# A change to a kernel

A Trainium2 kernel in raw Bass. Each change is traced through the code before it is run; then its result is given, and at the end why.

## The inputs

The reference program's inputs, by name, type and shape:

~~~text
x: float32 [4, 256, 256]
ctx_512: float32 [4, 256, 64]
L0_attn_W_DKV_w: float32 [64, 256]
L0_attn_W_DKV_b: float32 [64]
L0_attn_W_UK_w: float32 [2048, 64]
L0_attn_W_UK_b: float32 [2048]
L0_attn_W_UV_w: float32 [2048, 64]
L0_attn_W_UV_b: float32 [2048]
L0_attn_W_KR_w: float32 [64, 128]
L0_attn_W_KR_b: float32 [64]
L0_attn_W_DQ_w: float32 [192, 256]
L0_attn_W_DQ_b: float32 [192]
L0_attn_W_UQ_w: float32 [2048, 192]
L0_attn_W_UQ_b: float32 [2048]
L0_attn_W_QR_w: float32 [64, 128]
L0_attn_W_QR_b: float32 [64]
L0_attn_W_O_w: float32 [256, 2048]
L0_attn_W_O_b: float32 [256]
L0_xattn_W_k: float32 [64, 64]
L0_xattn_b_k: float32 [64]
L0_xattn_ln_gamma: float32 [256]
L0_xattn_ln_beta: float32 [256]
L0_ffn_w_router: float32 [256]
L0_ffn_wq: float32 [256, 2048]
L0_ffn_bq: float32 [2048]
L0_ffn_wk: float32 [256, 1024]
L0_ffn_bk: float32 [1024]
L0_ffn_wv: float32 [256, 1024]
L0_ffn_bv: float32 [1024]
L0_ffn_wo: float32 [2048, 256]
L0_ffn_w_gate: float32 [256, 1024]
L0_ffn_w_up: float32 [256, 1024]
L0_ffn_w_down: float32 [1024, 256]
L0_ffn_ln1_w: float32 [256]
L0_ffn_ln2_w: float32 [256]
L1_attn_w_qkv: float32 [768, 256]
L1_attn_b_qkv: float32 [768]
L1_attn_w_out: float32 [256, 256]
L1_attn_b_out: float32 [256]
L1_xattn_Wq: float32 [256, 256]
L1_xattn_Wkv_expand: float32 [512, 64]
L1_xattn_Wout: float32 [256, 256]
L1_ffn_gate_weight: float32 [28, 256]
L1_ffn_w_gate: float32 [28, 256, 176]
L1_ffn_w_up: float32 [28, 256, 176]
L1_ffn_w_down: float32 [28, 176, 256]
~~~

## The kernel

This version passes the check below. Parts that the changes do not touch are left out, as marked.

~~~python
from contextlib import ExitStack
import numpy as np
import concourse.bass as bass
# ... lines 4 to 9 stand in the diff
NEG = -1.0e30
NCH = 39
class Queue:
# ... lines 13 to 18 stand in the diff
    def wait(self, toks):
        need = {}
        for s, v in toks:
            if self.seen.get(s.name, 0) < v:
                need[s.name] = (s, max(v, need.get(s.name, (s, 0))[1]))
        for s, v in need.values():
            self.seen[s.name] = v
            self.ops.append(lambda e, s=s, v=v: e.wait_ge(s, v))
    def add(self, fn, toks=(), inc=True):
# ... lines 28 to 33 stand in the diff
        else:
            self.ops.append(fn)
        return (self.sem, self.n)
    def now(self):
        return (self.sem, self.n)
# ... lines 39 to 44 stand in the diff
        self.n = 0
    def load(self, q, out, in_, toks=()):
        q.wait(toks)
        self.n += 16
        q.ops.append(lambda e: e.dma_start(out, in_).then_inc(self.sem, 16))
        return (self.sem, self.n)
    def all(self):
        return (self.sem, self.n)
def tt(q, out, a, b, op, w=()):
    return q.add(lambda e: e.tensor_tensor(out, a, b, op), w)
def tsc(q, out, a, s1, s2, op0, op1=None, w=()):
    if op1 is None:
        return q.add(lambda e: e.tensor_scalar(out, a, s1, None, op0), w)
    return q.add(lambda e: e.tensor_scalar(out, a, s1, s2, op0, op1), w)
def stt(q, out, a, s, b, op0, op1, w=()):
    return q.add(lambda e: e.scalar_tensor_tensor(out=out, in0=a, scalar=s, in1=b, op0=op0, op1=op1), w)
def red(q, out, a, op, w=()):
    return q.add(lambda e: e.tensor_reduce(out, a, X, op), w)
def cp(q, out, a, w=()):
    return q.add(lambda e: e.tensor_copy(out, a), w)
def rec(q, out, a, w=()):
    return q.add(lambda e: e.reciprocal(out, a), w)
def act(q, out, a, func, w=(), bias=0.0, scale=1.0, accum=None):
    if accum is not None:
        return q.add(lambda e: e.activation(out, a, func, bias=bias, scale=scale, accum_out=accum), w)
    return q.add(lambda e: e.activation(out, a, func, bias=bias, scale=scale), w)
# ... lines 71 to 76 stand in the diff
def program(nc, D, out, debug=None):
    ctx = ExitStack()
    with ctx:
        def sb(name, shape, dt=F32):
            return ctx.enter_context(nc.sbuf_tensor(name, shape, dt))
        def sem(name):
            return ctx.enter_context(nc.semaphore(name))
        PE, V, A, G, SP = [Queue(sem("q_" + n), n == "pool") for n in ("pe", "dve", "act", "pool", "sp")]
        B = [ctx.enter_context(nc.psum_tensor(f"B{i}", [128, 512], F32)) for i in range(8)]
        free = [[] for _ in range(8)]
        x = sb("x", [128, 8, 256])
        xh = sb("xh", [128, 8, 256])
        xT = sb("xT", [128, 2, 1024])
        ctxT = sb("ctxT", [65, 1024])
        ident = sb("ident", [128, 128])
        utri = sb("utri", [128, 128])
        iota1 = sb("iota1", [128, 128])
        identb = sb("identb", [128, 128], BF16)
        negm = sb("negm", [128, 4, 128], BF16)
        ones = sb("ones", [128, 128])
        zb = sb("zb", [1, 512], BF16)
# ... lines 98 to 103 stand in the diff
            n = int(np.prod(shape))
            v = R[0:parts, off:off + n]
            if len(shape) == 2:
                v = v.rearrange("p (a b) -> p a b", b=shape[1])
            elif len(shape) == 3:
                v = v.rearrange("p (a b c) -> p a b c", b=shape[1], c=shape[2])
            return v
        class Carve:
            def __init__(self, R, size, at=0):
                self.R, self.size, self.at = R, size, at
            def __call__(self, *shape, parts=128):
                v = view(self.R, self.at, *shape, parts=parts)
                self.at += int(np.prod(shape))
                assert self.at <= self.size, self.at
                return v
        dsems = {}
        def load(group, out_, name, q=None, w=()):
            if group not in dsems:
                dsems[group] = DmaSem(sem("d_" + group))
# ... lines 123 to 129 stand in the diff
                    dsems["dbg"] = DmaSem(sem("d_dbg"))
                t = dsems["dbg"].load(SP, D["dbg"][n], x[:, :, :], toks)
                V.wait([t])
        def barrier():
            toks = [q.now() for q in (PE, V, A, G)]
            for q in (PE, V, A, G, SP):
                q.wait(toks)
            for f in free:
                f.clear()
        c1 = Carve(R1, 9248)
        wuq, wuk, wuv, wot = c1(16, 193), c1(16, 65), c1(16, 64), c1(16, 256)
# ... lines 141 to 169 left out
        bqkv = sb("bqkv", [128, 4096])
        fwo = sb("fwo", [128, 16, 256])
        fgu = sb("fgu", [128, 2, 2048])
        fwd = sb("fwd", [128, 8, 256])
# ... lines 174 to 179 left out
        fg = fgu[:, :, :].rearrange("p a b -> p (a b)")
        w1q = fg[:, 0:1536].rearrange("p (a b) -> p a b", a=2)
        b1q = fg[:, 1536:2304]
        w1o = fg[:, 2304:2816].rearrange("p (a b) -> p a b", a=2)
        b1o = fg[:, 2816:3072]
        xq = sb("xq", [128, 2, 4, 128])
        xk = sb("xk", [64, 4, 128])
        xv = fg[0:64, 3584:3840]
        xo = fg[:, 3072:3584].rearrange("p (a b) -> p a b", a=2)
        gt = sb("gt", [128, 2, 28])
        selm = bqkv[0:84, 0:NCH * 64].bitcast(BF16)
# ... lines 191 to 196 left out
        t_zb = G.add(lambda e: e.memset(zb[:, :], 0.0))
        def ln(t, w, eps=1e-5):
            a = V.add(lambda e: e.bn_stats(st[:, t, :], x[:, t, :]), w)
            a = V.add(lambda e: e.bn_aggr(mv[:, t, :], st[:, t, :]), [a])
            a = tsc(V, rs[:, t:t + 1], mv[:, t, 1:2], eps, None, ALU.add, w=[a])
            a = tt(G, rs[:, t:t + 1], rs[:, t:t + 1], mh[:, 0:1], ALU.pow, [a, t_mh])
            return tsc(V, xh[:, t, :], x[:, t, :], mv[:, t, 0:1], rs[:, t:t + 1], ALU.subtract, ALU.mult, [a])
        def xpose(t, w, bank, eng=None):
            for c in range(2):
                a = tr(PE, B[bank][:, c * 128:(c + 1) * 128], xh[:, t, c * 128:(c + 1) * 128], ident[:, :],
                       list(w) + free[bank] + [got("c")], inc=(c == 1))
            src = B[bank][:, 0:256].rearrange("p (c n) -> p c n", c=2)
            dst = xT[:, :, t * 128:(t + 1) * 128]
            if eng is V:
                a = cp(V, dst, src, [a])
            else:
                a = acopy(A, dst, src, [a])
            free[bank] = [a]
            return a
        c2 = Carve(R2, 13120)
# ... lines 217 to 227 left out
        O = [tail(2, 128) for _ in range(2)]
# ... lines 229 to 234 left out
        SA = float(128) ** -0.5
# ... lines 236 to 242 left out
        for hf in range(2):
# ... lines 244 to 264 left out
        free[5] = [b]
# ... lines 266 to 293 left out
        free[2] = [t_bo]
# ... lines 295 to 300 left out
        free[3] = [t_ts]
# ... lines 302 to 340 left out
        def T(j):
            s = j % 2
            for hh in range(2):
# ... lines 344 to 351 left out
                src = B[bk][:, :].rearrange("p (k q) -> p k q", k=2)
# ... lines 353 to 358 left out
        def PV(j):
# ... lines 360 to 369 left out
            src = B[5][:, 0:260].rearrange("p (g c) -> p g c", g=4)
            a = rec(V, rc[s], src[:, :, 64], [a])
            w = [a] + ([OTr_t[j - 2]] if j >= 2 else [])
            dst = O[s].rearrange("p q (h c) -> p (q h) c", h=2)
# ... lines 374 to 386 left out
        def OP(j):
            b, p = divmod(j, 8)
# ... lines 389 to 391 left out
            for qc in range(2):
                a = mm(PE, B[7][:, qc * 256:qc * 256 + 256], OT[s][:, qc * 128:qc * 128 + 128], U[:, p, :],
                       False, p == 7, [OT_t[j], t_U], qc == 1)
            OP_t[j] = a
            if p == 7:
                xv_ = x[:, 2 * b:2 * b + 2, :]
# ... lines 398 to 403 stand in the diff
                S(j)
            if 1 <= j <= NP:
                T(j - 1)
            if j + 1 < NP:
                QP(j + 1)
# ... lines 409 to 414 left out
        barrier()
        dump(0)
        c2 = Carve(R2, 13120)
# ... lines 418 to 425 left out
        for hf in range(2):
# ... lines 427 to 433 left out
        free[2] = [t_kvn]
# ... lines 435 to 439 left out
        for b in range(4):
# ... lines 441 to 447 left out
            for ic in range(2):
                a2 = mm(PE, B[bk][:, ic * 256:ic * 256 + 256], oX[s][:, ic * 128:ic * 128 + 128],
# ... lines 450 to 468 left out
        barrier()
        dump(1)
        c2 = Carve(R2, 13120)
# ... lines 472 to 487 left out
        SelT = sb("SelT", [128, 8, 128])
# ... lines 489 to 520 left out
        a2 = mm(PE, B[2][:, 4:8], ones[:, :], mT[:, 0, :], False, True, (), True)
# ... lines 522 to 535 left out
        free[3], free[4] = [t_x], [t_cs]
# ... lines 537 to 539 left out
        for hf in range(2):
# ... lines 541 to 574 left out
        for i, (eng, h0, nh) in enumerate(((V, 16, 4), (G, 20, 4), (V, 0, 4), (G, 4, 4), (V, 8, 4), (V, 12, 4))):
# ... lines 576 to 589 left out
        for i, h0 in enumerate([16, 20, 0, 4, 8, 12]):
# ... lines 591 to 597 left out
        SF = float(128) ** -0.5
# ... lines 599 to 642 left out
        for hf in range(2):
# ... lines 644 to 651 left out
            gp = B[2 + 2 * hf][:, :]
            up = B[3 + 2 * hf][:, :]
            th = view(R2, 4096 + hf * 512, 512)
# ... lines 655 to 659 left out
        for nm, dst in (("w1q", w1q), ("b1q", b1q), ("w1o", w1o), ("b1o", b1o), ("xv", xv), ("xo", xo)):
            load("m", dst, nm, SP, list(gu_t.values()))
        for m in range(8):
            a = mm(PE, B[6][:, 0:256], hT[:, m, :], fwd[:, m, :], m == 0, m == 7, [t_hT[m // 4]] + free[6], m == 7)
        a2 = tt(V, xs1, xs1, xs, ALU.subtract, [t_h, t_x1])
        a = tt(V, xs1, B[6][:, 0:256], xs1, ALU.add, [a, a2])
        a = tsc(V, xs1, xs1, sm[:, 2:3], None, ALU.mult, w=[a, t_gate])
        for b in range(4):
            bk = (0, 2)[b % 2]
            for c in range(2):
                a2 = mm(PE, B[bk][:, c * 256:c * 256 + 256], SelT[:, 2 * b + c, :], xs1, True, True,
                        [a, t_selT] + free[bk], c == 1)
            xv_ = x[:, 2 * b:2 * b + 2, :]
            a3 = tt(V, xv_, B[bk][:, :].rearrange("p (q n) -> p q n", q=2), xv_, ALU.add, [a2])
            free[bk] = [a3]
# ... lines 675 to 786 stand in the diff
                    for k in range(2):
                        m = mm(PE, B[7][:, cc * 256:cc * 256 + 256], xq[:, k, c, :], xT[:, k, bs],
                               k == 0, k == 1, [a, got("l")] + free[7], k == 1 and cc == 1)
# ... lines 790 to 823 stand in the diff
            m = i % 4
            w = [a] + ([xP[i - 4]] if i >= 4 else [])
            red(V, mxx[m][:, 0:1], B[bk][:, 0:128], ALU.max, w)
            a = red(V, mxx[m][:, 1:2], B[bk][:, 128:384], ALU.max)
            a = tsc(V, mxx[m][:, 2:4], mxx[m][:, 0:2], -SX, None, ALU.mult, w=[a])
            w = [a] + ([xT_t[i - 4]] if i >= 4 else [])
            act(A, Px[m][:, 0, :], B[bk][:, 0:128], ACT.Exp, w, bias=mxx[m][:, 2:3], scale=SX)
            a = act(A, Px[m][:, 1:3, :].rearrange("p a b -> p (a b)"), B[bk][:, 128:384], ACT.Exp, (),
# ... lines 832 to 1024 stand in the diff
        SP.wait([q.now() for q in (PE, V, A, G)])
        block = ctx.enter_context(nc.Block())
        @block.sync
        def _(e):
            SP.play(e)
# ... lines 1030 to 1041 left out
def lay(inp):
# ... lines 1043 to 1103 left out
    d["selm"] = e.reshape(84, NCH * 128).astype(bf)
    w = np.zeros((NCH * 128, 768), f)
    for u, nm in enumerate(("L1_ffn_w_gate", "L1_ffn_w_up")):
        a = i[nm].transpose(0, 2, 1).reshape(4928, 2, 128)
        full = np.zeros((NCH * 128, 2, 128), f)
        full[0:4928] = a
        full = full.reshape(NCH, 128, 2, 128).transpose(0, 3, 2, 1)
        w.reshape(NCH, 128, 6, 128)[:, :, u, :] = full[:, :, 0]
        w.reshape(NCH, 128, 6, 128)[:, :, 2 + u, :] = full[:, :, 1]
# ... lines 1113 to 1118 stand in the diff
    from concourse.bass_utils import run_bass_kernel_spmd as _run
    nc = _bacc.Bacc("TRN2", target_bir_lowering=False, num_devices=1)
    arrays, D = {}, {}
    for name, a in lay(inputs).items():
# ... lines 1123 to 1130 stand in the diff
    r = _run(nc, [arrays], core_ids=[0])
    if DEBUG:
        return r.results[0]["out_0"], r.results[0]["dbg"]
    return r.results[0]["out_0"]
~~~

## The check

Each version is built for the chip and then run in the instruction-level simulator with its race detector on. The run must end, and the outputs must be finite and agree with the reference within bounds. A version can fail by a data race, a semaphore race, a deadlock, NaN or inf, wrong values, a read of memory that it has not written, or a refusal by the build. The simulator fills memory that was never written with NaN and refuses most reads of bytes that still belong to an earlier tile.

## Change 1, to the kernel above

~~~diff
--- before.py
+++ after.py
@@ -4,6 +4,7 @@
 from concourse import mybir
 F32 = mybir.dt.float32
 BF16 = mybir.dt.bfloat16
+F32R = mybir.dt.float32r
 ALU = mybir.AluOpType
 ACT = mybir.ActivationFunctionType
 X = mybir.AxisListType.X
@@ -13,6 +14,7 @@
     def __init__(self, sem, chain=False):
         self.sem = sem
         self.n = 0
+        self.k = 0
         self.ops = []
         self.seen = {}
         self.chain = chain
@@ -28,6 +30,7 @@
         self.wait(toks)
         if self.chain and self.n:
             self.wait([self.now()])
+        self.k += 1
         if inc:
             self.n += 1
             self.ops.append(lambda e, fn=fn: fn(e).then_inc(self.sem, 1))
@@ -39,6 +42,7 @@
     def play(self, e):
         for f in self.ops:
             f(e)
+MARKS = []
 class DmaSem:
     def __init__(self, sem):
         self.sem = sem
@@ -71,6 +75,7 @@
 def acopy(q, out, a, w=()):
     return q.add(lambda e: e.activation(out, a, ACT.Copy), w)
 def mm(q, out, l, r, start, stop, w=(), inc=False):
+    q.k += l.dtype == F32
     return q.add(lambda e: e.matmul(out, l, r, start=start, stop=stop, skip_group_check=True), w, inc)
 def tr(q, out, a, ident, w=(), inc=False):
     return q.add(lambda e: e.transpose(out, a, ident), w, inc)
@@ -98,6 +103,7 @@
         st = sb("st", [128, 8, 6])
         mv = sb("mv", [128, 8, 2])
         rs = sb("rs", [128, 8])
+        r1_base = (nc.sbuf_base + 31) // 32 * 32
         R1 = sb("R1", [128, 9248])
         R2 = sb("R2", [128, 13120])
         def view(R, off, *shape, parts=128):
@@ -123,7 +129,10 @@
             return dsems[group].load(q or SP, out_, D[name], w)
         def got(group):
             return dsems[group].all()
+        def mark(name):
+            MARKS.append((name, {"pe": PE.k, "dve": V.k}))
         def dump(n):
+            mark(f"stage {n}")
             if debug:
                 toks = [q.now() for q in (PE, V, A, G)]
                 if "dbg" not in dsems:
@@ -398,6 +407,7 @@
                 a = tt(V, xv_, B[7][:, :].rearrange("p (q n) -> p q n", q=2), xv_, ALU.add, [a])
                 free[7] = [a]
                 x1_t[b] = a
+        mark("A setup")
         QP(0)
         for j in range(NP + 4):
             if j < NP:
@@ -675,112 +685,183 @@
         barrier()
         dump(2)
         load("lb", selm, "selm")
-        c1 = Carve(R1, 9248)
-        pr = [c1(4096) for _ in range(2)]
+        r1_at = r1_base
+        def over_r1(name, *shape):
+            nonlocal r1_at
+            t = nc.alloc_sbuf_tensor_at(name, [128, *shape], F32R, offset=r1_at)
+            r1_at += 4 * int(np.prod(shape))
+            assert r1_at <= r1_base + 4 * 9248
+            return t
+        xTh = over_r1("xTh", 2, 512)
+        xTl = over_r1("xTl", 2, 512)
+        hh_ = [over_r1(f"hh{i}", 512) for i in range(3)]
+        hl_ = [over_r1(f"hl{i}", 512) for i in range(3)]
+        uh_ = [over_r1(f"uh{i}", 512) for i in range(2)]
+        ul_ = [over_r1(f"ul{i}", 512) for i in range(2)]
+        dh_ = [over_r1(f"dh{i}", 256) for i in range(4)]
+        dl_ = [over_r1(f"dl{i}", 256) for i in range(4)]
         c2 = Carve(R2, 13120)
-        q1 = [c2(768) for _ in range(2)]
-        Sx = [c2(256) for _ in range(2)]
+        fwo_ = fwo[:, :, :].rearrange("p a b -> p (a b)")
+        fwd_ = fwd[:, :, :].rearrange("p a b -> p (a b)")
+        pr = fwo_
+        bq = Carve(bqkv, 4096, 2496)
+        q1 = [bq(768) for _ in range(2)]
+        sT = Carve(SelT[:, :, :].rearrange("p a b -> p (a b)"), 1024)
+        Sx = [sT(256) for _ in range(2)]
+        oa = [sT(256) for _ in range(2)]
         ms = [c2(16) for _ in range(2)]
-        oa = [c2(256) for _ in range(2)]
         oaT = [c2(2, 128) for _ in range(2)]
-        oT_t, l1_t = {}, {}
-        pend = {}
-        def bc(ap, shape):
-            return ap.to_broadcast(shape)
+        zin = [c2(2, 256) for _ in range(2)]
+        wsem = DmaSem(sem("d_scrw"))
+        zsem = DmaSem(sem("d_scrr"))
+        w_t, z_t, zt_t, op_t, oT_t, l1_t, prr = {}, {}, {}, {}, {}, {}, {}
         V.wait([got("m")])
         def l1a_proj(t):
             a = ln(t, [])
-            a = xpose(t, [a], 0 + t % 2)
+            a = xpose(t, [a], 0)
             s = t % 2
             xs_ = [xT[:, k, t * 128:t * 128 + 128] for k in range(2)]
             for k in range(2):
-                mm(PE, B[2 + 2 * s][:, :], xs_[k], w1q[:, k, 0:512], k == 0, k == 1, [a, got("m")] + free[2 + 2 * s])
+                b = mm(PE, B[0][:, :], xs_[k], w1q[:, k, 0:512], k == 0, k == 1, [a, got("m")] + free[0], k == 1)
+            w = [l1_t[t - 2]] if t - 2 in l1_t else []
+            free[0] = [tt(V, q1[s][:, 0:512], B[0][:, :], b1q[:, 0:512], ALU.add, [b] + w)]
             for k in range(2):
-                a = mm(PE, B[3 + 2 * s][:, 0:256], xs_[k], w1q[:, k, 512:768], k == 0, k == 1, free[3 + 2 * s], k == 1)
-            w = [a] + ([l1_t[t - 2]] if t >= 2 else [])
-            a1 = tt(V, q1[s][:, 0:512], B[2 + 2 * s][:, :], b1q[:, 0:512], ALU.add, w)
-            a2 = tt(V, q1[s][:, 512:768], B[3 + 2 * s][:, 0:256], b1q[:, 512:768], ALU.add, w)
-            free[2 + 2 * s] = [a1]
-            free[3 + 2 * s] = [a2]
-            pend[t] = a2
-        def l1a_attn(t):
+                b = mm(PE, B[1][:, 0:256], xs_[k], w1q[:, k, 512:768], k == 0, k == 1, free[1], k == 1)
+            b = tt(V, q1[s][:, 512:768], B[1][:, 0:256], b1q[:, 512:768], ALU.add, [b])
+            free[1] = [b]
+            return b
+        def l1a_attn(t, pool, ready):
             s = t % 2
-            a2 = pend[t]
-            qv = q1[s][:, 0:256].rearrange("p (h o d) -> p h o d", o=1, d=16)
-            kv_ = q1[s][:, 256:512].rearrange("p (o g d) -> p o g d", o=1, d=16)
-            vv = q1[s][:, 512:768].rearrange("p (o g d) -> p o d g", o=1, d=16)
-            pv4 = pr[s].rearrange("p (h g d) -> p h g d", g=16, d=16)
-            a = tt(V, pv4, bc(qv, [128, 16, 16, 16]), bc(kv_, [128, 16, 16, 16]), ALU.mult, [a2])
+            q3 = q1[s][:, 0:256].rearrange("p (h o d) -> p h o d", o=1, d=16)
+            k3 = q1[s][:, 256:512].rearrange("p (o g d) -> p o g d", o=1, d=16).to_broadcast([128, 4, 16, 16])
+            sh = [128, 4, 16, 16]
+            reds = []
+            engs = [G, V, G, V] if pool else [V] * 4
+            mt = []
+            for i in range(4):
+                pv4 = pr[:, i * 1024:(i + 1) * 1024].rearrange("p (h g d) -> p h g d", g=16, d=16)
+                mt.append(tt(engs[i], pv4, q3[:, 4 * i:4 * i + 4].to_broadcast(sh), k3, ALU.mult, [ready] + prr.get(i, [])))
+                if not pool:
+                    yield
+            for i in ((1, 3, 0, 2) if pool else range(4)):
+                pv4 = pr[:, i * 1024:(i + 1) * 1024].rearrange("p (h g d) -> p h g d", g=16, d=16)
+                Sv = Sx[s][:, i * 64:i * 64 + 64].rearrange("p (h g) -> p h g", g=16)
+                a = red(V, Sv, pv4, ALU.add, [mt[i]])
+                prr[i] = [a]
+                yield
             Sv = Sx[s].rearrange("p (h g) -> p h g", g=16)
-            a = red(V, Sv, pv4, ALU.add, [a])
             a = red(V, ms[s], Sv, ALU.max, [a])
             msb = ms[s].rearrange("p (h o) -> p h o", o=1).to_broadcast([128, 16, 16])
             a = tt(V, Sv, Sv, msb, ALU.subtract, [a])
             a = act(A, Sx[s], Sx[s], ACT.Exp, [a], scale=1.0 / 16.0)
+            yield
             a = red(V, ms[s], Sv, ALU.add, [a])
             a = rec(V, ms[s], ms[s], [a])
             a = tt(V, Sv, Sv, msb, ALU.mult, [a])
-            P4 = Sx[s].rearrange("p (h o g) -> p h o g", o=1, g=16)
-            a = tt(V, pv4, bc(P4, [128, 16, 16, 16]), bc(vv, [128, 16, 16, 16]), ALU.mult, [a])
-            a = red(V, oa[s].rearrange("p (h d) -> p h d", d=16), pv4, ALU.add,
-                    [a] + ([oT_t[t - 2]] if t >= 2 else []))
-            l1_t[t] = a
+            yield
+            tP = a
+            mt = []
+            if pool:
+                for i in range(4):
+                    Pg = Sx[s].rearrange("p (h g o) -> p g h o", g=16, o=1)[:, 4 * i:4 * i + 4].to_broadcast(sh)
+                    vg = q1[s][:, 512 + 64 * i:512 + 64 * i + 64].rearrange("p (g o d) -> p g o d", o=1, d=16).to_broadcast(sh)
+                    pv4 = pr[:, i * 1024:(i + 1) * 1024].rearrange("p (g h d) -> p g h d", h=16, d=16)
+                    mt.append(tt(engs[i], pv4, Pg, vg, ALU.mult, [tP] + prr[i]))
+                n = 0
+                for i in (1, 0, 3, 2):
+                    for g in range(4):
+                        a = mm(PE, B[0][:, 0:256], ident[:, :], pr[:, i * 1024 + g * 256:i * 1024 + g * 256 + 256],
+                               n == 0, n == 15, [mt[i]] + free[0], g == 3)
+                        n += 1
+                    prr[i] = [a]
+                a = acopy(A, oa[s], B[0][:, 0:256], [a] + ([oT_t[t - 2]] if t - 2 in oT_t else []))
+                free[0] = [a]
+                l1_t[t] = a
+                yield
+            else:
+                for i in range(4):
+                    P4 = Sx[s][:, i * 64:i * 64 + 64].rearrange("p (h o g) -> p h o g", o=1, g=16).to_broadcast(sh)
+                    vd = q1[s][:, 512:768].rearrange("p (o g d) -> p o d g", o=1, d=16).to_broadcast(sh)
+                    pv4 = pr[:, i * 1024:(i + 1) * 1024].rearrange("p (h d g) -> p h d g", g=16, d=16)
+                    mt.append(tt(V, pv4, P4, vd, ALU.mult, [tP] + prr[i]))
+                    yield
+                for i in range(4):
+                    pv4 = pr[:, i * 1024:(i + 1) * 1024].rearrange("p (h d g) -> p h d g", g=16, d=16)
+                    a = red(V, oa[s][:, i * 64:i * 64 + 64].rearrange("p (h d) -> p h d", d=16), pv4, ALU.add,
+                            [mt[i]] + ([oT_t[t - 2]] if t - 2 in oT_t else []))
+                    prr[i] = [a]
+                    yield
+                l1_t[t] = a
             b, c = divmod(t, 2)
             dst = D["scr"][b, :, c * 128:c * 128 + 128, :].rearrange("h n d -> n h d")
             w_t[t] = wsem.load(SP, dst, oa[s].rearrange("p (h d) -> p h d", d=16), [a])
             oT_t[t] = w_t[t]
             if c == 1:
                 src = D["scr"][b].rearrange("(q h) (m l) d -> (h m) q (l d)", q=2, l=16)
-                z_t[b] = zsem.load(A, zin[b % 2], src, [w_t[t - 1], w_t[t]] + ([zt_t[b - 2]] if b >= 2 else []))
+                z_t[b] = zsem.load(SP, zin[b % 2], src, [w_t[t - 1], w_t[t]] + ([zt_t[b - 2]] if b >= 2 else []))
         def l1a_out(b):
             for q in range(2):
                 t = 2 * b + q
                 for c in range(2):
-                    m = tr(PE, B[6][:, c * 128:c * 128 + 128], zin[b % 2][:, q, c * 128:c * 128 + 128], ident[:, :],
-                           [z_t[b]] + free[6], c == 1)
+                    m = tr(PE, B[1][:, c * 128:c * 128 + 128], zin[b % 2][:, q, c * 128:c * 128 + 128], ident[:, :],
+                           [z_t[b]] + free[1], c == 1)
                 zt_t[b] = m
-                m = acopy(A, oaT[q], B[6][:, 0:256].rearrange("p (c n) -> p c n", c=2), [m] + ([op_t[q]] if b else []))
-                free[6] = [m]
+                m = acopy(A, oaT[q], B[1][:, 0:256].rearrange("p (c n) -> p c n", c=2), [m] + ([op_t[q]] if b else []))
+                free[1] = [m]
                 for k in range(2):
-                    m = mm(PE, B[7][:, 0:256], oaT[q][:, k, :], w1o[:, k, :], k == 0, k == 1, [m] + free[7], k == 1)
+                    m = mm(PE, B[1][:, 256:512], oaT[q][:, k, :], w1o[:, k, :], k == 0, k == 1, [m] + free[1], k == 1)
                 op_t[q] = m
-                m = tt(V, x[:, t, :], B[7][:, 0:256], x[:, t, :], ALU.add, [m])
-                free[7] = [m]
-                tt(V, x[:, t, :], x[:, t, :], b1o, ALU.add, [m])
-        wsem = DmaSem(sem("d_scrw"))
-        zsem = DmaSem(sem("d_scrr"))
-        zin = [c2(2, 256) for _ in range(2)]
-        w_t, z_t, zt_t, op_t = {}, {}, {}, {}
-        l1a_proj(0)
-        for t in range(8):
-            if t < 7:
-                l1a_proj(t + 1)
-            l1a_attn(t)
-            if t % 2 == 0 and t:
-                l1a_out(t // 2 - 1)
-        l1a_out(3)
-        barrier()
-        dump(3)
-        c2 = Carve(R2, 13120)
+                m = tt(V, x[:, t, :], B[1][:, 256:512], x[:, t, :], ALU.add, [m])
+                free[1] = [m]
+                x3_t[t] = tt(V, x[:, t, :], x[:, t, :], b1o, ALU.add, [m])
+                yield
+        x3_t = {}
+        def l1a(tiles, pool):
+            ready = l1a_proj(tiles[0])
+            yield
+            for t in tiles:
+                nxt = ready
+                if t + 1 in tiles:
+                    nxt = l1a_proj(t + 1)
+                    yield
+                yield from l1a_attn(t, pool, ready)
+                ready = nxt
+                if t % 2 == 0 and t != tiles[0]:
+                    yield from l1a_out(t // 2 - 1)
+            for _ in range(3):
+                yield
+            yield from l1a_out(tiles[-1] // 2)
         qT_ = [c2(4, 256) for _ in range(2)]
         kT_ = [c2(4, 256) for _ in range(2)]
         va = [c2(2, 16, 17) for _ in range(2)]
         Px = [c2(3, 128) for _ in range(4)]
         PTx = [c2(3, 128) for _ in range(4)]
-        Ox = [c2(2, 256) for _ in range(2)]
-        OTx = [c2(2, 256) for _ in range(2)]
+        OxT = c2(4, 256)
+        Ox = view(fwd_, 0, 2, 256)
+        OTx = view(fwd_, 512, 2, 256)
         mxx = [c2(4) for _ in range(4)]
         rcx = c2(2, 16)
         t_v1 = [G.add(lambda e, s=s: e.memset(va[s][:, :, :, 16:17], 1.0)) for s in range(2)][-1]
+        t_ox = G.add(lambda e: e.memset(OxT, 0.0))
+        negx3 = sb("negx3", [128, 3, 128], BF16)
+        G.add(lambda e: e.memset(negx3[:, 1, :], 0.0))
+        G.add(lambda e: e.tensor_copy(negx3[:, 0, :], negm[:, 0, :]), [got("kb")])
+        t_ng = G.add(lambda e: e.tensor_copy(negx3[:, 2, :], negm[:, 0, :]))
+        negx = negx3[:, :, :]
         pre = {}
+        last_S, last_PV, ox_t, on_t, ot_t = {}, {}, {}, {}, {}
+        xP, xT_t, xPT, xPV = {}, {}, {}, {}
+        SX = 0.25
+        x4_t = {}
         def l1x_pre(b):
             s = b % 2
             for t in (2 * b, 2 * b + 1):
-                a = ln(t, [])
+                a = ln(t, [x3_t[t]])
                 a = xpose(t, [a], 6, V)
             bs = slice(b * 256, b * 256 + 256)
             w = [last_S[b - 2]] if b >= 2 else []
             toks = []
+            yield
             for g in range(2):
                 for cc in range(2):
                     c = 2 * g + cc
@@ -790,34 +871,33 @@
                 m = acopy(A, qT_[s][:, 2 * g:2 * g + 2, :], B[7][:, :].rearrange("p (c n) -> p c n", c=2), [m] + w)
                 free[7] = [m]
                 toks.append(m)
+                yield
                 for cc in range(2):
                     m = mm(PE, B[6][:, cc * 256:cc * 256 + 256], xk[:, 2 * g + cc, :], ctxT[0:64, bs], True, True,
                            free[6], cc == 1)
                 m = cp(V, kT_[s][:, 2 * g:2 * g + 2, :], B[6][:, :].rearrange("p (c n) -> p c n", c=2), [m] + w)
                 free[6] = [m]
                 toks.append(m)
+                yield
             w = [last_PV[b - 2]] if b >= 2 else []
             for c in range(2):
-                m = mm(PE, B[7][:, c * 256:c * 256 + 256], ctxT[0:64, (2 * b + c) * 128:(2 * b + c) * 128 + 128], xv[:, :],
+                m = mm(PE, B[7][:, c * 256:c * 256 + 256], ctxT[0:64, (2 * b + c) * 128:(2 * b + c) * 128 + 128], xv,
                        True, True, free[7], c == 1)
             for c in range(2):
                 m2 = acopy(A, va[s][:, c, :, 0:16], B[7][:, c * 256:c * 256 + 256].rearrange("p (h d) -> p h d", d=16),
                            [m, t_v1] + w)
             free[7] = [m2]
             pre[b] = toks + [m2]
-        last_S, last_PV = {}, {}
-        xS, xP, xT_t, xPT, xPV, xN = {}, {}, {}, {}, {}, {}
-        SX = 0.25
-        NH = 64
-        def xs_step(i):
-            b, h = divmod(i, 16)
+            yield
+        def xs_step(b, h):
+            i = b * 16 + h
             s = b % 2
             c, j = divmod(h, 4)
-            bk = (0, 1, 2)[i % 3]
+            bk = 2 + i % 2
             r = slice(32 * j, 32 * j + 32)
             Q = qT_[s][r, c, :]
             Kk = kT_[s][r, c, :]
-            mm(PE, B[bk][:, 0:384], identb[:, :], negx, True, False, pre[b] + free[bk])
+            mm(PE, B[bk][:, 0:384], identb[:, :], negx, True, False, pre[b] + free[bk] + [t_ng])
             mm(PE, B[bk][:, 0:128], Q[:, 0:128], Kk[:, 0:128], False, True)
             a = mm(PE, B[bk][:, 128:384], Q[:, 128:256], Kk[:, 0:256], False, True, (), True)
             last_S[b] = a
@@ -832,193 +912,262 @@
                     bias=mxx[m][:, 3:4], scale=SX)
             free[bk] = [a]
             xP[i] = a
-        def xt_step(i):
+        def xt_step(b, h):
+            i = b * 16 + h
             m = i % 4
-            bk = 3
             for c in range(3):
-                a = tr(PE, B[bk][:, c * 128:c * 128 + 128], Px[m][:, c, :], ident[:, :], [xP[i]] + free[bk], c == 2)
+                a = tr(PE, B[4][:, c * 128:c * 128 + 128], Px[m][:, c, :], ident[:, :], [xP[i]] + free[4], c == 2)
             xT_t[i] = a
             w = [a] + ([xPV[i - 4]] if i >= 4 else [])
-            a = (cp if i % 3 == 0 else acopy)((V if i % 3 == 0 else A), PTx[m], B[bk][:, 0:384].rearrange("p (c n) -> p c n", c=3), w)
-            free[bk] = [a]
+            a = acopy(A, PTx[m], B[4][:, 0:384].rearrange("p (c n) -> p c n", c=3), w)
+            free[4] = [a]
             xPT[i] = a
-        def xpv_step(i):
-            b, h = divmod(i, 16)
+        def xpv_step(b, h):
+            i = b * 16 + h
             s = b % 2
             m = i % 4
-            w = [xPT[i]]
-            mm(PE, B[4][:, h * 17:h * 17 + 17], PTx[m][:, 0, :], va[s][:, 0, h, :], True, True, w + free[4])
-            mm(PE, B[5][:, h * 17:h * 17 + 17], PTx[m][:, 1, :], va[s][:, 0, h, :], True, False, w + free[5])
-            a = mm(PE, B[5][:, h * 17:h * 17 + 17], PTx[m][:, 2, :], va[s][:, 1, h, :], False, True, (), True)
+            c, j = divmod(h, 4)
+            o = B[5][32 * j:32 * j + 17, 0:256]
+            mm(PE, o, va[s][:, 0, h, :], PTx[m][:, 0:2, :], True, False, [xPT[i]] + free[5])
+            a = mm(PE, o[:, 128:256], va[s][:, 1, h, :], PTx[m][:, 2, :], False, True, (), True)
             xPV[i] = a
             last_PV[b] = a
+            for_rows = slice(32 * j, 32 * j + 17)
+            a = cp(V, OxT[for_rows, c, :], o, [a, t_ox] + ([ox_t[b - 1]] if b - 1 in ox_t else []))
+            free[5] = [a]
+            ot_t[b] = a
         def x_end(b):
-            s = b % 2
             for qc in range(2):
-                src = B[4 + qc][:, 0:272].rearrange("p (h d) -> p h d", d=17)
-                a = rec(V, rcx[:, qc, :], src[:, :, 16], [last_PV[b]])
-                a = tt(V, Ox[s][:, qc, :].rearrange("p (h d) -> p h d", d=16), src[:, :, 0:16],
+                for c in range(4):
+                    m = tr(PE, B[6][:, c * 128:c * 128 + 128], OxT[:, c, qc * 128:qc * 128 + 128], ident[:, :],
+                           [ot_t[b]] + free[6], c == 3)
+                if qc == 1:
+                    ox_t[b] = m
+                src = B[6][:, :].rearrange("p (h d) -> p h d", d=32)
+                a = rec(V, rcx[:, qc, :], src[:, :, 16], [m])
+                a = tt(V, Ox[:, qc, :].rearrange("p (h d) -> p h d", d=16), src[:, :, 0:16],
                        rcx[:, qc, :].rearrange("p (h o) -> p h o", o=1).to_broadcast([128, 16, 16]), ALU.mult,
-                       [a] + ([xN[b - 2]] if b >= 2 else []))
-                free[4 + qc] = [a]
+                       [a] + ([on_t[b - 1]] if b - 1 in on_t else []))
+                free[6] = [a]
+            yield
             for c in range(2):
                 for qc in range(2):
-                    m = tr(PE, B[6][:, c * 256 + qc * 128:c * 256 + qc * 128 + 128], Ox[s][:, qc, c * 128:c * 128 + 128],
+                    m = tr(PE, B[6][:, c * 256 + qc * 128:c * 256 + qc * 128 + 128], Ox[:, qc, c * 128:c * 128 + 128],
                            ident[:, :], [a] + free[6], c == 1 and qc == 1)
-            xN[b] = m
-            m = acopy(A, OTx[s], B[6][:, :].rearrange("p (c n) -> p c n", c=2), [m])
+            on_t[b] = m
+            m = acopy(A, OTx, B[6][:, :].rearrange("p (c n) -> p c n", c=2), [m] + ([x4_pe[b - 1]] if b - 1 in x4_pe else []))
             free[6] = [m]
             for qc in range(2):
                 for k in range(2):
-                    a = mm(PE, B[7][:, qc * 256:qc * 256 + 256], OTx[s][:, k, qc * 128:qc * 128 + 128], xo[:, k, :],
+                    a = mm(PE, B[7][:, qc * 256:qc * 256 + 256], OTx[:, k, qc * 128:qc * 128 + 128], xo[:, k, :],
                            k == 0, k == 1, [m] + free[7], k == 1 and qc == 1)
+            x4_pe[b] = a
             xv_ = x[:, 2 * b:2 * b + 2, :]
             a = tt(V, xv_, B[7][:, :].rearrange("p (q n) -> p q n", q=2), xv_, ALU.add, [a])
             free[7] = [a]
-        negx = negm[:, 0:3, :]
-        negx3 = sb("negx3", [128, 3, 128], BF16)
-        a = G.add(lambda e: e.memset(negx3[:, 1, :], 0.0))
-        G.add(lambda e: e.tensor_copy(negx3[:, 0, :], negm[:, 0, :]), [got("kb")])
-        t_ng = G.add(lambda e: e.tensor_copy(negx3[:, 2, :], negm[:, 0, :]))
-        negx = negx3[:, :, :]
-        PE.wait([t_ng])
-        l1x_pre(0)
-        for i in range(NH + 3):
-            if i < NH:
-                xs_step(i)
-                if i % 16 == 8 and i // 16 < 3:
-                    l1x_pre(i // 16 + 1)
-            if 2 <= i <= NH + 1:
-                xt_step(i - 2)
-            if i >= 3:
-                xpv_step(i - 3)
-                if (i - 3) % 16 == 15:
-                    x_end((i - 3) // 16)
-        barrier()
-        dump(4)
-        c2 = Carve(R2, 13120)
+            x4_t[b] = a
+            yield
+        x4_pe = {}
+        def l1x(b0, first_pre=True):
+            if first_pre:
+                yield from l1x_pre(b0)
+            late = []
+            heads = [(b, h) for b in (b0, b0 + 1) for h in range(16)]
+            extra_ = []
+            for i in range(len(heads) + 4):
+                if i < len(heads):
+                    xs_step(*heads[i])
+                    if i == 6:
+                        extra_.append(l1x_pre(b0 + 1))
+                if 2 <= i <= len(heads) + 1:
+                    xt_step(*heads[i - 2])
+                if i >= 4:
+                    xpv_step(*heads[i - 4])
+                    if heads[i - 4][1] == 15:
+                        b = heads[i - 4][0]
+                        extra_.append(x_end(b))
+                        if b == b0:
+                            extra_.append(router(2 * b, 2 * b + 1))
+                if extra_ and next(extra_[0], "end") == "end":
+                    extra_.pop(0)
+                yield
+            for g in extra_:
+                yield from g
+            yield from router(2 * b0 + 2, 2 * b0 + 3)
+        xTm = xT
         p30 = [c2(30) for _ in range(2)]
         r30 = [c2(30) for _ in range(2)]
         m8b = [c2(8) for _ in range(2)]
         rr = [c2(4) for _ in range(2)]
-        NR = 3
-        ring = [c2(768) for _ in range(NR)]
-        thb = [c2(512) for _ in range(2)]
-        hb = [c2(512) for _ in range(4)]
-        yo = [c2(512) for _ in range(2)]
+        cwr = [c2(28) for _ in range(2)]
         cwp = [sb(f"cwp{i}", [128, 3, 28], BF16) for i in range(2)]
-        cwr = [c2(28) for _ in range(2)]
-        cwT = sb("cwT", [84, 1024], BF16)
-        BT = ctx.enter_context(nc.psum_tensor("BT", [128, 512], BF16)) if False else None
+        cwT = fg[0:84, 3840:4096].bitcast(BF16)
         for i in range(2):
             G.add(lambda e, i=i: e.memset(p30[i][:, 28:29], 2.0))
             t_pad = G.add(lambda e, i=i: e.memset(p30[i][:, 29:30], 3.0))
+        cw_t, cwc_t, xs_t = {}, {}, {}
+        moe_last = []
+        def router(*tiles):
+            for t in tiles:
+                s = t % 2
+                bk = 6 + s
+                hs = slice((t % 4) * 128, (t % 4) * 128 + 128)
+                a = ln(t, [x4_t[t // 2]])
+                for c in range(2):
+                    a2 = tr(PE, B[bk][:, c * 128:c * 128 + 128], xh[:, t, c * 128:c * 128 + 128], ident[:, :],
+                            [a] + free[bk], c == 1)
+                src = B[bk][:, 0:256].rearrange("p (c n) -> p c n", c=2)
+                f = acopy(A, xT[:, :, t * 128:t * 128 + 128], src, [a2])
+                h_ = acopy(A, xTh[:, :, hs], src, moe_last)
+                l_ = tt(V, xTl[:, :, hs], src, xTh[:, :, hs], ALU.subtract, [h_])
+                free[bk] = [h_, l_]
+                xs_t[t] = l_
+                yield
+                for k in range(2):
+                    a = mm(PE, B[bk][:, 256:284], xT[:, k, t * 128:t * 128 + 128], gt[:, k, :], k == 0, k == 1,
+                           [f, l_] + free[bk], k == 1)
+                lg = B[bk][:, 256:284]
+                a = V.add(lambda e, s=s, lg=lg: e.tensor_reduce(rr[s][:, 0:1], lg, X, ALU.max, negate=True), [a])
+                a = act(A, p30[s][:, 0:28], lg, ACT.Exp, [a, t_pad], bias=rr[s][:, 0:1], accum=rr[s][:, 1:2])
+                free[bk] = [a]
+                yield
+                a = rec(V, rr[s][:, 2:3], rr[s][:, 1:2], [a])
+                a = tsc(V, p30[s][:, 0:28], p30[s][:, 0:28], rr[s][:, 2:3], None, ALU.mult, w=[a])
+                a = V.add(lambda e, s=s: e.max(m8b[s], p30[s]), [a])
+                a = V.add(lambda e, s=s: e.match_replace(r30[s], m8b[s], p30[s], 0.0), [a])
+                a = tt(V, r30[s][:, 0:28], p30[s][:, 0:28], r30[s][:, 0:28], ALU.subtract, [a])
+                a = red(V, rr[s][:, 3:4], r30[s][:, 0:28], ALU.add, [a])
+                a = tsc(V, rr[s][:, 3:4], rr[s][:, 3:4], 1e-20, None, ALU.add, w=[a])
+                a = rec(V, rr[s][:, 3:4], rr[s][:, 3:4], [a])
+                a = tsc(V, cwr[s], r30[s][:, 0:28], rr[s][:, 3:4], None, ALU.mult, w=[a])
+                w = [cw_t[t - 2]] if t >= 2 else []
+                a = cp(V, cwp[s][:, 0, :], cwr[s], [a] + w)
+                a = tt(V, cwr[s], cwr[s], cwp[s][:, 0, :], ALU.subtract, [a])
+                a = cp(V, cwp[s][:, 1, :], cwr[s], [a])
+                a = tt(V, cwr[s], cwr[s], cwp[s][:, 1, :], ALU.subtract, [a])
+                a = cp(V, cwp[s][:, 2, :], cwr[s], [a])
+                yield
+                pb = B[bk][:, :].bitcast(BF16)
+                a = tr(PE, pb[0:84, 0:128], cwp[s][:, :, :].rearrange("p a b -> p (a b)"), identb[:, :],
+                       [a] + free[bk], True)
+                cw_t[t] = a
+                a = cp(V, cwT[:, hs], pb[0:84, 0:128], [a] + moe_last)
+                free[bk] = [a]
+                cwc_t[t] = a
+                yield
+        NR = 2
+        ring = [c2(768) for _ in range(NR)]
+        thb = [view(fwd_, 1024 + 512 * i, 512) for i in range(2)]
         rd = [DmaSem(sem(f"ring{i}")) for i in range(NR)]
-        ring_free = [[] for _ in range(NR)]
         steps = [(hf, c) for hf in range(2) for c in range(NCH)]
-        ring_t = {}
+        ring_t, ring_free = {}, [[] for _ in range(NR)]
+        usp, dsp, g_t, h_t, hrd, hp_t, up_pe = {}, {}, {}, {}, {}, {}, {}
+        LAG = 2
         def fetch(n):
             if n < len(steps):
-                s = n % NR
-                ring_t[n] = rd[s].load(SP, ring[s], D["wmo"][steps[n][1], :, :], ring_free[s])
-        for n in range(NR):
-            fetch(n)
-        cw_t = {}
-        for t in range(8):
-            s = t % 2
-            a = ln(t, [])
-            a = xpose(t, [a], s)
-            for k in range(2):
-                a = mm(PE, B[2 + s][:, 0:28], xT[:, k, t * 128:t * 128 + 128], gt[:, k, :], k == 0, k == 1,
-                       [a] + free[2 + s], k == 1)
-            lg = B[2 + s][:, 0:28]
-            a = V.add(lambda e, s=s, lg=lg: e.tensor_reduce(rr[s][:, 0:1], lg, X, ALU.max, negate=True), [a])
-            a = act(A, p30[s][:, 0:28], lg, ACT.Exp, [a, t_pad], bias=rr[s][:, 0:1], accum=rr[s][:, 1:2])
-            free[2 + s] = [a]
-            a = rec(V, rr[s][:, 2:3], rr[s][:, 1:2], [a])
-            a = tsc(V, p30[s][:, 0:28], p30[s][:, 0:28], rr[s][:, 2:3], None, ALU.mult, w=[a])
-            a = V.add(lambda e, s=s: e.max(m8b[s], p30[s]), [a])
-            a = V.add(lambda e, s=s: e.match_replace(r30[s], m8b[s], p30[s], 0.0), [a])
-            a = tt(V, r30[s][:, 0:28], p30[s][:, 0:28], r30[s][:, 0:28], ALU.subtract, [a])
-            a = red(V, rr[s][:, 3:4], r30[s][:, 0:28], ALU.add, [a])
-            a = tsc(V, rr[s][:, 3:4], rr[s][:, 3:4], 1e-20, None, ALU.add, w=[a])
-            a = rec(V, rr[s][:, 3:4], rr[s][:, 3:4], [a])
-            a = tsc(V, cwr[s], r30[s][:, 0:28], rr[s][:, 3:4], 0.5, ALU.mult, ALU.mult, [a])
-            w = [cw_t[t - 2]] if t >= 2 else []
-            a = cp(V, cwp[s][:, 0, :], cwr[s], [a] + w)
-            a = tt(V, cwr[s], cwr[s], cwp[s][:, 0, :], ALU.subtract, [a])
-            a = cp(V, cwp[s][:, 1, :], cwr[s], [a])
-            a = tt(V, cwr[s], cwr[s], cwp[s][:, 1, :], ALU.subtract, [a])
-            a = cp(V, cwp[s][:, 2, :], cwr[s], [a])
-            pb = B[4 + s][:, :].bitcast(BF16)
-            a = tr(PE, pb[0:84, 0:128], cwp[s][:, :, :].rearrange("p a b -> p (a b)"), identb[:, :], [a] + free[4 + s], True)
-            cw_t[t] = a
-            a = cp(V, cwT[:, t * 128:t * 128 + 128], pb[0:84, 0:128], [a])
-            free[4 + s] = [a]
-            t_cw = a
-            t_xT = a
-        bi = 0
-        e_t, hb_rd = {}, {}
-        acc_b = [[4, 5], [4, 5]]
+                ring_t[n] = rd[n % NR].load(SP, ring[n % NR], D["wmo"][steps[n][1], :, :], ring_free[n % NR])
+        def wsplit(n):
+            if n < len(steps):
+                s, r, d = n % 2, ring[n % NR], n % 4
+                w = [ring_t[n]] + ([up_pe[n - 2]] if n >= 2 else [])
+                a = acopy(A, uh_[s][:, :], r[:, 0:512], w)
+                b = tt(G, ul_[s][:, :], r[:, 0:512], uh_[s][:, :], ALU.subtract, [a])
+                usp[n] = [a, b]
+                a = acopy(A, dh_[d][:, :], r[:, 512:768], [hrd[n - 4]] if n >= 4 else [])
+                b = tt(G, dl_[d][:, :], r[:, 512:768], dh_[d][:, :], ALU.subtract, [a])
+                dsp[n] = [a, b]
+                ring_free[n % NR] = [b]
+                fetch(n + NR)
+        def three(out_, lh, ll, rh, rl, start, stop, w, inc=False):
+            mm(PE, out_, lh, rh, start, False, w)
+            mm(PE, out_, lh, rl, False, False)
+            return mm(PE, out_, ll, rh, False, stop, (), inc)
         def moe_up(n):
-            nonlocal bi
             hf, c = steps[n]
-            M = 128 if c < NCH - 1 else 64
-            cs_ = slice(hf * 512, hf * 512 + 512)
-            s = n % NR
-            W = ring[s].rearrange("p (j m) -> p j m", m=128)
-            bk = [(0, 1, 2, 3, 6, 7)[(bi + i) % 6] for i in range(3)]
-            bi += 3
+            s = n % 2
+            Wh = uh_[s][:, :].rearrange("p (j m) -> p j m", m=128)
+            Wl = ul_[s][:, :].rearrange("p (j m) -> p j m", m=128)
+            bk = [4 + (3 * n + i) % 4 for i in range(3)]
             for u in range(2):
                 for k in range(2):
-                    a = mm(PE, B[bk[u]][0:M, :], W[:, 2 * k + u, 0:M], xT[:, k, cs_], k == 0, k == 1,
-                           [ring_t[n], t_xT] + free[bk[u]], k == 1)
+                    a = three(B[bk[u]][:, :], Wh[:, 2 * k + u, :], Wl[:, 2 * k + u, :], xTh[:, k, :], xTl[:, k, :],
+                              k == 0, k == 1, usp[n] + [xs_t[4 * hf + q] for q in range(4)] + free[bk[u]], k == 1)
                 if u == 0:
                     g_ = a
-            a = mm(PE, B[bk[2]][0:M, :], selm[:, c * 128:c * 128 + M], cwT[:, cs_], True, True,
-                   [t_cw, got("lb")] + free[bk[2]], True)
-            gp, up, cb = [B[i][0:M, :] for i in bk]
-            th = thb[n % 2][0:M, :]
-            h = hb[n % 4][0:M, :]
-            w = [e_t[n - 2]] if n >= 2 else []
-            t1 = act(A, th, gp, ACT.Tanh, [g_] + w, scale=0.5)
-            t1 = stt(V, th, th, 1.0, gp, ALU.add, ALU.mult, [t1])
+            up_pe[n] = a
+            a = mm(PE, B[bk[2]][:, :], selm[:, c * 128:c * 128 + 128], cwT, True, True,
+                   [cwc_t[4 * hf + q] for q in range(4)] + [got("lb")] + free[bk[2]], True)
+            gp, up, cb = [B[i][:, :] for i in bk]
+            th = thb[s]
+            t1 = act(A, th, gp, ACT.Silu, [g_] + ([hp_t[n - 2]] if n >= 2 else []))
             free[bk[0]] = [t1]
-            t1 = tt(V, th, th, up, ALU.mult, [t1, a])
+            t1 = tt(V, th, up, th, ALU.mult, [t1, a])
             free[bk[1]] = [t1]
-            w = [hb_rd[n - 4]] if n >= 4 else []
-            t1 = tt(V, h, th, cb, ALU.mult, [t1] + w)
+            t1 = tt(V, th, cb, th, ALU.mult, [t1])
             free[bk[2]] = [t1]
-            e_t[n] = t1
+            m = n % 3
+            w = [t1] + ([hrd[n - 3]] if n >= 3 else [])
+            a1 = acopy(A, hh_[m][:, :], th, w)
+            a2 = tt(G, hl_[m][:, :], th, hh_[m][:, :], ALU.subtract, [a1])
+            hp_t[n] = a2
+            h_t[n] = [a1, a2]
+        outs = []
         def moe_down(n):
             hf, c = steps[n]
-            M = 128 if c < NCH - 1 else 64
-            W = ring[n % NR]
-            h = hb[n % 4][0:M, :]
+            m = n % 3
             if c == 0:
                 for q in range(2):
-                    mm(PE, B[4 + q][:, :], zb[0:1, 0:128], zb[0:1, :], True, False, [t_zb] + free[4 + q])
+                    mm(PE, B[2 + q][:, :], zb[0:1, 0:128], zb[0:1, :], True, False, [t_zb] + free[2 + q])
             for q in range(4):
-                a = mm(PE, B[4 + q // 2][:, (q % 2) * 256:(q % 2) * 256 + 256], h[:, q * 128:q * 128 + 128],
-                       W[0:M, 512:768], False, c == NCH - 1, [e_t[n]], q == 3)
-            hb_rd[n] = a
-            ring_free[n % NR] = [a]
-            fetch(n + NR)
+                qs = slice(q * 128, q * 128 + 128)
+                a = three(B[2 + q // 2][:, (q % 2) * 256:(q % 2) * 256 + 256], hh_[m][:, qs], hl_[m][:, qs],
+                          dh_[n % 4][:, :], dl_[n % 4][:, :], False, c == NCH - 1, h_t[n] + dsp[n], q == 3)
+            hrd[n] = a
             if c == NCH - 1:
+                moe_last[:] = [a]
                 for q in range(2):
                     t0 = 4 * hf + 2 * q
                     xv_ = x[:, t0:t0 + 2, :]
-                    b = tt(V, xv_, B[4 + q][:, :].rearrange("p (q n) -> p q n", q=2), xv_, ALU.add, [a])
-                    free[4 + q] = [b]
+                    b = tt(V, xv_, B[2 + q][:, :].rearrange("p (q n) -> p q n", q=2), xv_, ALU.add, [a])
+                    free[2 + q] = [b]
                     outs.append(dsems["out"].load(SP, D["outv"][:, t0:t0 + 2, :], xv_, [b]))
+        def moe(hf):
+            n0 = hf * NCH
+            for c in range(NCH + LAG):
+                if c < NCH:
+                    wsplit(n0 + c + 1)
+                    moe_up(n0 + c)
+                if c >= LAG:
+                    moe_down(n0 + c - LAG)
+                yield
         dsems["out"] = DmaSem(sem("d_out"))
-        outs = []
-        if True:
-            for n in range(len(steps) + 1):
-                if n < len(steps):
-                    moe_up(n)
-                if n >= 1:
-                    moe_down(n - 1)
+        for n in range(NR):
+            fetch(n)
+        def drive(main, side, ratio):
+            due = 0.0
+            for _ in main:
+                due += ratio
+                while side is not None and due >= 1.0:
+                    due -= 1.0
+                    if next(side, "end") == "end":
+                        side = None
+            return side
+        mark("L1 start")
+        for _ in l1a(range(0, 4), True):
+            pass
+        mark("L1A h0")
+        side = l1a(range(4, 8), False)
+        side = drive(l1x(0), side, 1.0)
+        wsplit(0)
+        mark("L1X h0")
+        side = drive(moe(0), side, 2.0)
+        for _ in side or ():
+            pass
+        mark("MoE h0")
+        drive(l1x(2), None, 0)
+        mark("L1X h1")
+        drive(moe(1), None, 0)
+        mark("end")
         if debug:
             SP.wait([dsems["dbg"].all()])
         SP.wait([dsems["out"].all()])
@@ -1113,6 +1262,9 @@
     w[0:4928, 512:768] = i["L1_ffn_w_down"].reshape(4928, 256)
     d["wmo"] = w.reshape(NCH, 128, 768)
     return {k: np.ascontiguousarray(v) for k, v in d.items()}
+def extra(nc, D, o):
+    D["scr"] = nc.dram_tensor("scr", (4, 16, 256, 16), F32).ap()
+    D["outv"] = o.rearrange("b (c p) n -> p (b c) n", p=128)
 DEBUG = None
 def kernel(**inputs):
     import concourse.bacc as _bacc
@@ -1123,8 +1275,7 @@
         arrays[f"in_{name}"] = a
         D[name] = nc.dram_tensor(f"in_{name}", a.shape, mybir.dt.from_np(a.dtype), kind="ExternalInput").ap()
     o = nc.dram_tensor("out_0", (4, 256, 256), F32, kind="ExternalOutput").ap()
-    D["scr"] = nc.dram_tensor("scr", (4, 16, 256, 16), F32).ap()
-    D["outv"] = o.rearrange("b (c p) n -> p (b c) n", p=128)
+    extra(nc, D, o)
     if DEBUG:
         D["dbg"] = nc.dram_tensor("dbg", (5, 128, 8, 256), F32, kind="ExternalOutput").ap()
     program(nc, D, o, DEBUG)
~~~

### Trace

1. The diff, hunk by hunk.
- `F32R`, `Queue.k`, `MARKS`, `mark`: host-side counters; `mm` reads `l.dtype`.
- `r1_base`: R1's address. `over_r1` lays F32R tensors (xTh, xTl, hh, hl, uh, ul, dh, dl) on it.
- Layer-1 self attention becomes generator `l1a`: banks 0 and 1; pr on fwo, q1 on bqkv, Sx/oa on SelT; z load moved from A to SP.
- Cross attention becomes `l1x`: S banks 2/3, T bank 4, PV transposed into bank 5 by column strips, OxT, banks 6/7.
- Router: generator, banks 6/7, cwT on fgu.
- MoE: hi/lo split, `three`, Silu, up banks 4–7, down banks 2/3, ring of 2. Barriers and dumps 3 and 4 go.
- `extra` holds the two DRAM names, called before `program`.

2. Space. R1: 1024+1024+1536+1536+1024+1024+1024+1024 = 9216 words of 9248. R2: ms 32, oaT 512, zin 1024, qT and kT 4096, va 1088, Px and PTx 3072, OxT 1024, mxx and rcx 48, router 200, ring 1536: 12632 of 13120. bqkv: selm ends at 2496, q1 at 4032 of 4096. SelT: 512+512 = 1024. fwd: Ox, OTx, thb fill 2048. fg: xv ends at 3840, cwT takes 3840:4096, which is 512 bf16. Nothing overlaps inside a region, and the old contents sit behind `barrier()`, which SP also waits on. The code of `alloc_sbuf_tensor_at` and `sbuf_base` is not printed; 128 spare bytes remain.

3. Does a token get looked up before it exists? In `l1x(0)`, i=6 appends `l1x_pre(1)`; six yields, i=6..11, set `pre[1]` before head 16 at i=16. At i=19 `x_end(0)` is appended to an empty list and runs at once to its first yield, so `ox_t[0]` is set before `xpv_step` of batch 1 at i=20. It ends at i=21; `router(0, 1)` runs i=22..29 and ends at 30. At i=35 `x_end(1)` starts, the tail loop finishes it, then router(2, 3). `x4_t[t // 2]` therefore exists each time. `x3_t` 0..3 come from the fully drained first `l1a`, 4..7 from the drained side before `l1x(2)`. Every wait names an operation already emitted, so no cycle of queues can form, including on SP with ring fetches and z loads mixed.

4. Self attention, pool form. Chunks 0 and 2 multiply on G, 1 and 3 on V, all SBUF. Is Sx[0] overwritten at tile 2 while G still reads it for tile 0? The first reduction, chunk 1, waits only a V product. But in tile 1 V waited `mt[0]`, a later G operation than tile 0's, and G is chained. Ordered. The `ident` matmuls sum 16 slices `(g h d)` into B[0], first start, last stop; each waits `mt[i]`. The slice `4 * i` of g in Sx pairs with v's `512 + 64 * i`: result sum over g, in (h d), as the old reduction. `prr[i]` then holds PE's token, and the next writer of that chunk waits it. The V form splits by head and gives the same sum.

5. The shared DMA semaphore. `w_t[t]` counts 16(t+1) on wsem. The z load is on SP, behind the waits for both writes, and no later write has been issued by then: exact. The oa rewrite waits `oT_t[t - 2]` with the write of t-1 possibly in flight. The Trainium skill warns that two in-flight DMAs on one semaphore can satisfy an early threshold. Does the change widen this? Tile 2 waited 16 with write 1 outstanding in the removed loop too, on the same SP queue; now the waiter is A instead of V. The exposure is not increased, though on the chip it is a real weakness; it keeps some doubt. For zsem, z3 follows V's attn(7), which follows V's add in `l1a_out(2)`, which follows PE's read of z2: ordered.

6. Banks while generators interleave. l1a keeps 0 and 1; l1x 2–7; MoE 2–7 starts after l1x(0) is emitted, with free lists carried. l1a_out uses both halves of bank 1: the matmul at 256:512 waits the A copy of 0:256, then V's add frees it. Router: `free[bk] = [h_, l_]`; f precedes h_ on A, so PE's write to 256:284 waits for all readers. No two engines meet in a bank.

7. PV. `o = B[5][32 * j:32 * j + 17, 0:256]`; first matmul start covers 256 columns in quadrant j, the second adds to 128:256. The skill's zero region is bank × quadrant, so only this head's bits clear. `free[5]` then makes the next head wait for V's copy. Column 0:128 takes keys 0:128, columns 128:256 take both key blocks: causal pattern kept. Start partitions 0/32/64/96 are the legal column tiles. A 2-D output against a `[2,128]` moving operand has the same form as the printed negx matmul. OxT rows 17..31 of each strip: read by transposes, written by `t_ox`, awaited by cp. Transposed column c·128+32j+d, `d=32` gives h=4c+j, denominator at 16. Right.

8. xs/xt/xpv lags. At iteration i, Px waits `xT_t[i - 4]`, set at i-2. PTx of head i at iteration i+2 waits `xPV[i - 4]`; xpv has reached i-3. For i=32 the tokens of 28 exist. Ox, OTx and OxT wait on `on_t`, `x4_pe`, `ox_t`.

9. MoE by hand. n=0: wsplit(0) before the loop; c=0 runs wsplit(1), up(0); c=2 runs wsplit(3), up(2), down(0). wsplit(n) needs `up_pe[n - 2]`, and `hrd[n - 4]`, finished one iteration earlier. n=39 at c=38: hrd[35] from c=37. hh with three slots: up(n) needs hrd[n-3], emitted in the previous iteration. thb waits `hp_t[n - 2]`, G's last read. Ring slot: freed by G's dl, which waited A's dh read; later refill on its own semaphore. Banks n=0: 4,5,6; n=1: 7,4,5; all with free lists. Last chunk, M=128: gate, up and down pads are zero in `lay`, so Silu gives zero.

10. Values. `Silu(g)*up*cw` equals the old tanh form with its 0.5, and the 0.5 on cwr is gone. hi·hi + hi·lo + lo·hi drops only lo·lo. Operands of the F32R matmuls are all written as F32R by A, V or G. No VectorE operation takes two PSUM inputs, and no G operation touches PSUM. Silu is in the skill's list of functions.

11. Second half. xTh, xTl and cwT are rewritten for tiles 4–7 behind `moe_last`, PE's last down of half 0, which follows all up reads; xTl is behind h_. The x tiles: x3 and x4 each reach V by a wait in ln, and the output DMA waits the last add. xh and xT rewrites follow V or PE tokens that come after the older reads.

12. Weighing. No certain fault appears. The riskiest new accesses are the R1 overlay, closed by `barrier()` and the 9216-word sum, and xTh's reuse across halves, closed by `h_ = acopy(A, xTh[:, :, hs], src, moe_last)`. Residual doubts are builder acceptance of the overlay and the shared wsem threshold. The forecast is that the version passes.

Verdict before the run: it passes the check (chance of passing: 77 in 100).

### Result

The version failed with a semaphore race.

~~~text
SemaphoreRace: Activation (I-8444) waits for semaphore $116 d_scrw >= 16, which can be met by SP (I-111) (incremented it to 16) and also by SP (I-113) (incremented it to 32): on hardware the wait may pass after either.
~~~

## Trying a fix

Activation's wait `d_scrw >= 16` is tile 2's `acopy(A, oa[s], ...)` on `oT_t[0]`. SP's I-111 is the write of tile 0, reaching 16; I-113 is tile 1's, reaching 32. Write 1 depends only on tile 1's `oa`, so it is ordered neither after that wait nor after write 0 and can supply part of the 16. Step 5 saw this threshold but wrongly called the old exposure equal. There, `zsem.load(A, ...)` made A wait for 32 before tile 2's `Exp`, which V awaited before waiting for 16. Changing it to `zsem.load(SP, ...)` removed that order. A repair can count each `oa` slot separately: a same-slot write follows the reuse wait. This keeps the z load on SP and covers every tile. `zsem` loads are already ordered behind PE's earlier waits.

~~~diff
--- before.py
+++ after.py
@@ -713,5 +713,5 @@
         oaT = [c2(2, 128) for _ in range(2)]
         zin = [c2(2, 256) for _ in range(2)]
-        wsem = DmaSem(sem("d_scrw"))
+        wsem = [DmaSem(sem(f"d_scrw{i}")) for i in range(2)]
         zsem = DmaSem(sem("d_scrr"))
         w_t, z_t, zt_t, op_t, oT_t, l1_t, prr = {}, {}, {}, {}, {}, {}, {}
@@ -795,5 +795,5 @@
             b, c = divmod(t, 2)
             dst = D["scr"][b, :, c * 128:c * 128 + 128, :].rearrange("h n d -> n h d")
-            w_t[t] = wsem.load(SP, dst, oa[s].rearrange("p (h d) -> p h d", d=16), [a])
+            w_t[t] = wsem[s].load(SP, dst, oa[s].rearrange("p (h d) -> p h d", d=16), [a])
             oT_t[t] = w_t[t]
             if c == 1:
~~~

Tile t's write now shares a semaphore only with tile t-2's, and it follows the `oa` rewrite that waited for that earlier write. SP's z load waits on both semaphores before any later write is issued. One more semaphore is used and no memory. The remaining risk is a later fault hidden by the first, in the overlay, the F32R matmuls or the interleaved generators; passing is the likelier outcome. Chance of passing: 80 in 100.

The patched version passed the check.

The run confirms the repair under the check; the patched version was not run on a chip. Two alternating semaphores cure the fault: each reuse wait precedes the next write on its semaphore. The z load stays on SP, and no overlap or part of the change is given up; one more semaphore is used. Counting each `oa` slot apart is one repair and not the only one: a wait by A for both writes before tile 2's `acopy` would also close this race. Each semaphore counts the writes of all four tiles of one parity, not only those of tiles t and t-2.

## Why change 1 failed

The deciding rule is in the DMA section of the Trainium skill: with two DMAs in flight on one semaphore, engine completions of the later can fill the earlier one's count. A chip could therefore overwrite `oa[0]` while tile 0's write still reads it. Before the change, A's two waits for the z load merged into one for both writes, ahead of V's reduction into `oa`.

The trace in hindsight. Step 5 went wrong. It cited the warning, then closed with "The exposure is not increased" on the ground that the removed loop had the same form. It never followed the queue on which the old z load stood. Step 1 had noted "z load moved from A to SP", but no step asked which waits A lost. The printed diff shows it: `z_t[b] = zsem.load(A` calls `q.wait(toks)` on A, before the next tile's `act(A, Sx[s], ...)`, whose result V needs. Step 5's word "exact" for the z load is true, but only of SP's own wait.

Step 12 then ranked the shared threshold as a residual doubt, although the check fails a version by a semaphore race. Tile 4 is covered, because `l1a_out(1)` comes first. Tile 6's wait for 80, with write 5 on the same semaphore, looks like tile 2's, since `l1a_out(2)` is emitted only after `l1a_attn` of tile 6. Another path orders it in the printed interleaving: `wsplit(0)` calls `fetch(2)` on SP behind the z load's wait for 96, A waits for that load in `wsplit(2)`, and V waits for A's Silu of `moe_up(1)` before tile 6's first reduction into `oa`.

To carry over. When a DMA moves to another queue, list the waits that its old queue performed for it and see which later waits on a shared DMA semaphore relied on them. A wait below the latest increment is safe where each increment that it does not count is ordered after the wait, or after the increments that the wait counted, or has already been waited for on a path that leads to this wait, as A's wait for 32 was before the change.
